# A change to a kernel

A Trainium2 kernel in raw Bass. Each change is traced through the code before it is run; then its result is given, and at the end why.

## The inputs

From the reference program:

~~~python
kernel_name = 'mk_macaron_d1_jaxref_r8_922ee9'
~~~

The reference program's inputs, by name, type and shape:

~~~text
L0_attn_x: float32 [8, 512, 128]
L0_attn_w1_w: float32 [128, 128]
L0_attn_w1_b: float32 [128]
L0_attn_v1_w: float32 [128, 128]
L0_attn_v1_b: float32 [128]
L0_attn_w2_w: float32 [128, 128]
L0_attn_w2_b: float32 [128]
L0_attn_conv_w: float32 [128, 1, 3]
L0_attn_A: float32 [128, 16]
L0_attn_B_ssm: float32 [128, 16]
L0_attn_C_ssm: float32 [128, 16]
L0_attn_D_ssm: float32 [128]
L0_ffn_Wr: float32 [8, 128]
L0_ffn_br: float32 [8]
L0_ffn_W1: float32 [8, 512, 128]
L0_ffn_b1: float32 [8, 512]
L0_ffn_W2: float32 [8, 128, 512]
L0_ffn_b2: float32 [8, 128]
L0_ffn_ln_w: float32 [128]
L0_ffn_ln_b: float32 [128]
~~~

## The kernel

This version passes the check below. Parts that the changes do not touch are left out, as marked.

~~~python
from collections import namedtuple
from contextlib import ExitStack
import concourse.bass as bass
from concourse import mybir
F32 = mybir.dt.float32
F16 = mybir.dt.float16
I32 = mybir.dt.int32
ALU = mybir.AluOpType
ACT = mybir.ActivationFunctionType
X_AXIS = mybir.AxisListType.X
P = 128
D = 128
BATCH, SEQ = 8, 512
GROUPS = 2
CHUNK = 16
STEPS = CHUNK
# ... lines 17 to 19 left out
EXPERTS = 8
HIDDEN = 512
# ... lines 22 to 32 left out
STATES = 16
CPG = P // CHUNK
CGROUPS = D // CPG
QUADS = STEPS // 4
LN_EPS_BLOCK = 1e-5
LN_EPS_FFN = 1e-12
# ... lines 39 to 47 left out
def build(nc, x, projections, ssm_rows, same_channel, WrT_in, br, W1T_in, W1_last, W2T_in, vectors, out):
    ctx = ExitStack()
    with ctx:
        def sb(name, shape, dt=F32):
            return ctx.enter_context(nc.sbuf_tensor(name, shape, dt))
        def sem(name):
            return ctx.enter_context(nc.semaphore(name))
# ... lines 55 to 60 left out
        y_ps = [ctx.enter_context(nc.psum_tensor(f"y_ps{i}", [P, 512], F32)) for i in range(2)]
# ... lines 62 to 77 left out
        ident = sb("ident", [P, P])
        before = sb("before", [P, P])
        ones = sb("ones", [P, P])
# ... lines 81 to 83 left out
        WrT = sb("WrT", [P, EXPERTS])
        projT = sb("projT", [P, 5, D])
        w1T = sb("w1T", [P, D])
        ssm_in = sb("ssm_in", [P, 3 * STATES + 1])
# ... lines 88 to 94 left out
        same_c = sb("same_c", [P, CPG])
        T = sb("T", [P, CGROUPS, CHUNK * CPG])
        U = sb("U", [P, CGROUPS, STATES * CPG])
# ... lines 98 to 114 left out
        gate = halves[:, 1].rearrange("p j d -> p (j d)").bitcast(F32).rearrange("p (j d) -> p j d", j=STEPS)
        routed = hid[:, :, :, :].rearrange("p a b c -> p (a b c)").rearrange("p (j n) -> p j n", n=P)
# ... lines 117 to 123 stand in the diff
        var = sb("var", [P, STEPS])
        rstd = sb("rstd", [P, NORMS, STEPS])
        shift = sb("shift", [P, NORMS, STEPS])
        t1 = sb("t1", [P, STEPS])
# ... lines 128 to 153 left out
        S1, INV1, S2, INV2, SH, INVH, INVY = (scales[:, k:k + 1] for k in range(7))
        x_in = [[sem(f"x_in{g}_{k}") for k in range(QUADS)] for g in range(GROUPS)]
# ... lines 156 to 167 stand in the diff
        normed_s = sem("normed_s")
        highs_ready = sem("highs_ready")
# ... lines 170 to 184 left out
        ssm_back = sem("ssm_back")
        ssm_mats = sem("ssm_mats")
# ... lines 187 to 193 stand in the diff
        tile_out = [sem(f"tile_out{h}") for h in range(2)]
        z_ready = sem("z_ready")
# ... lines 196 to 202 left out
        x_final = sem("x_final")
        def units(index, *kinds):
# ... lines 205 to 212 stand in the diff
        def mixer_end(g):
            r = GROUPS + g
# ... lines 215 to 221 stand in the diff
        def bank(key):
            return banks[aux_index[key] % BANKS]
        def wait_bank(pe, key):
            n = aux_index[key]
            if n >= BANKS:
                pe.wait_ge(aux_free[n % BANKS], n // BANKS)
        def wait_unit(eng, key):
            eng.wait_ge(aux_full, aux_index[key] + 1)
        def wait_emptied(eng, key):
            n = aux_index[key]
            eng.wait_ge(aux_free[n % BANKS], n // BANKS + 1)
        def freed(ins, key):
            ins.then_inc(aux_free[aux_index[key] % BANKS], 1)
        def free_now(eng, key):
            eng.sem_inc(aux_free[aux_index[key] % BANKS], 1)
        def evicted(eng, kind, index, quads):
            for k in quads:
# ... lines 239 to 248 stand in the diff
        SCALAR_NORMED += [(("c", 2), 2), (("c", 2), 3)]
        def norm_steps(key):
            return slice(4 * key[2], 4 * key[2] + 4) if len(key) == 3 else slice(0, STEPS)
        def norm_width(key):
            return D - 1 if key[0] == "a" else D
        def wait_normed(eng, key, quad):
# ... lines 255 to 263 stand in the diff
            return ap.rearrange("(a n) -> a n", a=1)
        def uses(half, n):
            return (n + 1 - half) // 2
        def tile_experts(eng, r, i):
            word = eng.value_load(owners[0:1, r % GROUPS, i // WORD_TILES:i // WORD_TILES + 1])
            return [(word >> (DIGIT * k)) & (EXPERTS - 1) for k in range(WORD_TILES)]
        def run_tiles(eng, r, step):
            owned = []
            for i in range(TILES):
                if i % WORD_TILES == 0:
                    owned += tile_experts(eng, r, i)
                n = r * TILES + i
# ... lines 276 to 282 stand in the diff
        def weight_part(n):
            k = n % (WEIGHT_PARTS // 2)
            at = slice(k * (2 * W_HALF // (WEIGHT_PARTS // 2)), (k + 1) * (2 * W_HALF // (WEIGHT_PARTS // 2)))
            if n < WEIGHT_PARTS // 2:
                return w1_in[:, at], W1T[:, :, :, :].rearrange("p k e f -> p k (e f)")[:, :, at], S1
            return w2_in[:, at], W2T[:, :, :, :, :].rearrange("p k e c h -> p k (e c h)")[:, :, at], S2
        @block.sync
        def _(sp):
# ... lines 291 to 302 stand in the diff
                rows = slot_x[g].rearrange("(p a) d -> p (a d)", p=P)
                whole = ROW // ZERO * ZERO
                sp.dma_start(rows[:, 0:whole].rearrange("p (n m) -> p n m", m=ZERO),
                             zero_rows.unsqueeze(1).to_broadcast([P, ROW // ZERO, ZERO])).then_inc(zeroed[g], 16)
# ... lines 307 to 312 stand in the diff
            sp.dma_start(taps_dram, taps[:, :]).then_inc(ssm_dram, 16)
            sp.dma_start(decay_dram, decay[:, :, :]).then_inc(ssm_dram, 16)
            sp.dma_start(readout_dram, readout[:, :, :]).then_inc(ssm_dram, 16)
            sp.wait_ge(ssm_dram, 48)
            for j in range(CHUNK):
                at = slice(j * CPG, (j + 1) * CPG)
                back = CHUNK - 1 - j
                sp.dma_start(mT[at], taps_dram.rearrange("(g c) t -> c g t", c=CPG)[:, :, back:back + CHUNK])\
                    .then_inc(ssm_back, 16)
                sp.dma_start(mU[at], decay_dram.rearrange("(g c) k s -> c g k s", c=CPG)[:, :, back, :])\
                    .then_inc(ssm_back, 16)
                sp.dma_start(mV[at], readout_dram.rearrange("(g c) s t -> c g s t", c=CPG)[:, :, j, :])\
# ... lines 325 to 327 left out
            sp.dma_start(projT[:, 3:5, :], projections[:, 1:3, :]).then_inc(rest_in, 16)
            sp.dma_start(w1T[:, :], projections[:, 0, :]).then_inc(rest_in, 16)
            sp.dma_start(vec[:, :, :], vectors.to_broadcast([P, VECS, D])).then_inc(rest_in, 16)
            def load_tile(r, i):
                tile = tile_at(r * TILES + i)
                if tile.n >= RING:
                    sp.wait_ge(z_ready, tile.n + 1 - RING)
# ... lines 335 to 337 left out
            def store_tile(r, i):
                tile = tile_at(r * TILES + i)
                sp.wait_ge(y_taken, tile.n + 1)
                sp.dma_start(slot_y[r % GROUPS][i * TILE:(i + 1) * TILE, :].rearrange("(a p) d -> p a d", p=P),
                             tile_y[:, tile.half]).then_inc(tile_out[tile.half], 16)
            def start_run(r):
                g = r % GROUPS
                sp.wait_ge(scattered[g], 16 * 2 * STEPS * (r // GROUPS + 1))
                if r >= GROUPS:
                    wait_gathered(sp, g, 1)
# ... lines 348 to 362 left out
            stores = [(0, slice(0, STEPS))] + [(1, slice(4 * k, 4 * k + 4)) for k in range(QUADS)]
            for n, (g, at) in enumerate(stores):
                sp.wait_ge(x_final, n + 1)
                sp.dma_start(token_rows(out_rows, g)[:, at], resid[:, g, at]).then_inc(x_out, 16)
            sp.wait_ge(x_out, 16 * len(stores))
            for half in range(2):
                sp.wait_ge(tile_out[half], 16 * uses(half, TILES * RUNS))
        @block.gpsimd
        def _(pool):
            steps = 0
            def settle(ins):
                nonlocal steps
# ... lines 375 to 386 stand in the diff
                nc.gpsimd.memset(low_first[:, e:e + 1], float(EXPERTS - e))
            nc.gpsimd.iota(tile_start[:, :], pattern=[[TILE, DIGITS]], base=0, channel_multiplier=0,
# ... lines 389 to 398 left out
            pool.sem_inc(pool_const, 1)
# ... lines 400 to 415 left out
            def gather(r):
# ... lines 417 to 423 left out
                for quad in range(QUADS):
                    for k in range(2):
                        for j in range(4 * quad, 4 * quad + 4):
# ... lines 427 to 433 stand in the diff
                pool.wait_ge(decay_in, 1)
                state_row = lambda k: ssm_in[:, k * STATES:(k + 1) * STATES]
                mult(cb[:, :], state_row(1), state_row(2))
                for k in (1, 2, 4, 8):
                    settle(mult(decay[:, k + 1:2 * k + 1, :], decay[:, 1:k + 1, :],
                                decay[:, k:k + 1, :].to_broadcast([P, k, STATES])))
                nc.gpsimd.tensor_copy(readout[:, :, CHUNK], decay[:, CHUNK, :])
                mult(readout[:, :, 0:CHUNK], decay[:, 1:CHUNK + 1, :].rearrange("p k s -> p s k"),
                     cb[:, :].unsqueeze(2).to_broadcast([P, STATES, CHUNK]))
                settle(mult(tap_terms[:, :, :], decay[:, 0:CHUNK, :],
                            cb[:, :].unsqueeze(1).to_broadcast([P, CHUNK, STATES])))
                width = STATES
                while width > 2:
                    width //= 2
                    settle(add(tap_terms[:, :, 0:width], tap_terms[:, :, 0:width], tap_terms[:, :, width:2 * width]))
                settle(add(taps[:, CHUNK - 1:], tap_terms[:, :, 0], tap_terms[:, :, 1]))
                add(taps[:, CHUNK - 1:CHUNK], taps[:, CHUNK - 1:CHUNK], ssm_in[:, 3 * STATES:]).then_inc(ssm_const, 1)
# ... lines 451 to 458 left out
            gather(GROUPS + 1)
            for g in range(GROUPS):
# ... lines 461 to 473 stand in the diff
                src = bank(key)
                ins = nc.scalar.activation(turned[:, 1 + 4 * k:5 + 4 * k, :], src, ACT.Copy)
# ... lines 476 to 486 left out
                freed(ins, key)
            applied = iter(SCALAR_NORMED)
            def apply_norm(key, *quads):
                n, g, width = norms.index(key), key[1] % GROUPS, norm_width(key)
                src = xn if key[0] == "c" else resid
                act.wait_ge(stats_ready, n + 1)
                for quad in quads:
                    assert next(applied) == (key, quad)
                    for j in range(4 * quad, 4 * quad + 4):
                        ins = nc.scalar.activation(xn[:, g, j, 0:width], src[:, g, j, 0:width], ACT.Identity,
                                                   bias=shift[:, n, j:j + 1], scale=rstd[:, n, j:j + 1])
                    ins.then_inc(normed_s, 1)
            def split_high(r, *quads):
                g = r % GROUPS
                for quad in quads:
                    wait_normed(act, ("x", r), quad)
                    at = slice(4 * quad, 4 * quad + 4)
                    nc.scalar.activation(halves[:, g, at, 0:D - 1], xn[:, g, at, 0:D - 1], ACT.Copy)\
                        .then_inc(highs_ready, 1)
            def turn_rows(r, k):
                key = ("xT", r, k)
                wait_unit(act, key)
                freed(nc.scalar.activation(routed[:, 4 * k:4 * k + 4, :], bank(key), ACT.Copy), key)
            def exp_gap(r):
# ... lines 511 to 517 stand in the diff
                act.wait_ge(scales_ready, 1)
                for n in range(WEIGHT_PARTS):
                    src, dst, scale = weight_part(n)
                    nc.scalar.activation(dst[:, 0], src, ACT.Copy, scale=scale).then_inc(weight_hi, 1)
            def gelu(tile):
# ... lines 523 to 526 left out
                nc.scalar.activation(hid[:, half], z_ps[half][:, :, :], ACT.Gelu, scale=INV1).then_inc(gelu_done, 1)
# ... lines 528 to 530 left out
                nc.scalar.activation(hid_hi[tile.slot], hid[:, half], ACT.Copy, scale=SH).then_inc(hi_ready, 1)
# ... lines 532 to 534 left out
            def copy_conv(g, k):
                key = ("conv", g, k)
                by_cg = mix[:, :].rearrange("p (g j c) -> p j g c", g=CGROUPS, c=CPG)
                wait_unit(act, key)
                freed(nc.scalar.activation(by_cg[:, 4 * k:4 * k + 4],
                                           bank(key).rearrange("p (j g c) -> p j g c", j=4, c=CPG), ACT.Copy), key)
            def silu_conv(g, k):
                key = ("cT", g, k)
                wait_unit(act, key)
                freed(nc.scalar.activation(ssm_x[:, 4 * k:4 * k + 4, :], bank(key), ACT.Silu), key)
            def silu_gates(g, k):
                key = ("v", g, k)
# ... lines 547 to 558 stand in the diff
                turn_rows(1, k)
            weights_hi()
            apply_norm(("x", 1), 0, 1, 2, 3)
            split_high(1, 0, 1, 2, 3)
            exp_gap(0)
            exp_gap(1)
            wait_unit(act, ("logits", 1))
# ... lines 566 to 568 left out
            apply_norm(("c", 0), 2, 3)
            apply_norm(("a", 0), 2, 3)
# ... lines 571 to 573 left out
            silu_gates(0, 0)
            silu_gates(0, 1)
            silu_gates(0, 2)
            copy_conv(0, 1)
            silu_gates(0, 3)
            copy_conv(0, 2)
            copy_conv(0, 0)
            copy_conv(0, 3)
# ... lines 582 to 586 left out
            apply_norm(("c", 1), 1)
            turn_rows(2, 0)
            apply_norm(("c", 1), 2)
            turn_rows(2, 1)
            apply_norm(("c", 1), 3)
# ... lines 592 to 594 left out
            apply_norm(("a", 1), 1, 2)
            copy_turned("aT", 1, 0)
            copy_turned("aT", 1, 1)
# ... lines 598 to 618 stand in the diff
            for k in range(QUADS):
                copy_turned("yT", 1, k)
            wait_unit(act, ("logits", 2))
            for k in range(QUADS):
                turn_rows(3, k)
            apply_norm(("x", 3), 0, 1, 2, 3)
            split_high(3, 0, 1, 2, 3)
            exp_gap(2)
            exp_gap(3)
            wait_unit(act, ("logits", 3))
# ... lines 629 to 631 left out
            apply_norm(("c", 2), 2, 3)
        @block.tensor
        def _(pe):
            def turn(key, sources, rows=P):
                wait_bank(pe, key)
                for i, src in enumerate(sources):
                    ins = nc.tensor.transpose(bank(key)[:, i * P:i * P + src.shape[0]], src,
                                              ident[0:src.shape[0], 0:src.shape[0]])
                ins.then_inc(aux_full, 1)
# ... lines 641 to 643 left out
            def turn_resid(r, k):
                g = r % GROUPS
                if r < GROUPS:
                    pe.wait_ge(x_in[g][k], 16)
                else:
                    wait_emptied(pe, ("o", g, k))
                turn(("xT", r, k), [resid[:, g, 4 * k + i, :] for i in range(4)])
            def centre_sums():
                key = ("centre",)
                wait_bank(pe, key)
                nc.tensor.matmul(bank(key)[:, 0:EXPERTS], ones[:, :], WrT[:, :], start=True, stop=True)\
                    .then_inc(aux_full, 1)
            def logits(r, k):
                key = ("logits", r)
                if k == 0:
                    wait_bank(pe, key)
                wait_emptied(pe, ("xT", r, k))
                for j in range(4 * k, 4 * k + 4):
                    ins = nc.tensor.matmul(bank(key)[:, j * EXPERTS:(j + 1) * EXPERTS], routed[:, j, :],
                                           WrT[:, :], start=True, stop=True)
                if k == QUADS - 1:
                    ins.then_inc(aux_full, 1)
            def ranks(r):
                key = ("ranks", r)
                wait_bank(pe, key)
                pe.wait_ge(ones_counted, r + 1)
                nc.tensor.matmul(bank(key)[:, 0:EXPERTS], before[:, :], rank[:, :, STEPS - 1],
# ... lines 671 to 676 stand in the diff
                    wait_bank(pe, key)
                    pe.wait_ge(ready, 2 - step)
                    if step == 0:
                        ins = nc.tensor.transpose(bank(key)[0:2, 0:P], big[:, 0:2], ident[:, :])
                    else:
                        ins = nc.tensor.matmul(bank(key)[:, 0:2], ones[0:2, :], big_diag[:, :], start=True, stop=True)
                    ins.then_inc(aux_full, 1)
            def wait_all_emptied(last):
                for n in range(max(aux_index[last] + 1 - BANKS, 0), aux_index[last] + 1):
                    wait_emptied(pe, aux[n])
            w1_flat = W1T[:, :, :, :].rearrange("p k e f -> p (k e f)")
            w2_flat = W2T[:, :, :, :, :].rearrange("p k e c h -> p (k e c h)")
            def hidden(tile, e):
# ... lines 690 to 694 left out
                for c in range(FC):
                    z = z_ps[half][:, c, :]
                    w_hi = w1_flat[:, bass.ds(e * HIDDEN + c * P, P)]
# ... lines 698 to 728 left out
            def conv(g, k):
# ... lines 730 to 737 left out
                ins.then_inc(aux_full, 1)
            def gate_product(g, k):
# ... lines 740 to 745 left out
                ins.then_inc(aux_full, 1)
# ... lines 747 to 751 left out
            def states_product(g, k):
# ... lines 753 to 759 left out
                ins.then_inc(aux_full, 1)
            def output_product(g, k):
# ... lines 762 to 770 left out
                ins.then_inc(aux_full, 1)
# ... lines 772 to 776 left out
            def project(g, k):
# ... lines 778 to 783 left out
                ins.then_inc(aux_full, 1)
# ... lines 785 to 792 left out
            def finish_mixer(g):
# ... lines 794 to 801 left out
                turn_resid(r, 0)
                project(g, 3)
                turn_resid(r, 1)
                logits(r, 0)
                turn_resid(r, 2)
                logits(r, 1)
# ... lines 808 to 826 stand in the diff
                logits(1, k)
            spread_largest()
            ranks(1)
            pe.wait_ge(weights_ready, 1)
            wait_all_emptied(("ranks", 1))
# ... lines 832 to 840 left out
            conv(0, 1)
            gate_product(0, 3)
            for k in (2, 0, 3):
                conv(0, k)
# ... lines 845 to 848 left out
            finish_mixer(0)
            for k in range(QUADS):
# ... lines 851 to 858 stand in the diff
            scan_inputs(1)
            for k in range(QUADS):
                output_product(1, k)
            finish_mixer(1)
            ranks(3)
            wait_all_emptied(("ranks", 3))
# ... lines 865 to 867 left out
        def _(dve):
            steps = 0
            def settle(ins):
                nonlocal steps
                steps += 1
                ins.then_inc(v_step, 1)
                dve.wait_ge(v_step, steps)
                return ins
# ... lines 876 to 878 left out
            def measure(key, *quads):
                g = key[1] % GROUPS
                src = (xn if key[0] == "c" else resid)[:, g]
                for quad in quads:
                    if key in (("x", 0), ("x", 1)):
                        dve.wait_ge(x_in[g][quad], 16)
                    for j in range(4 * quad, 4 * quad + 4):
                        ins = nc.vector.bn_stats(st[:, g, j, :], src[:, j, :])
                settle(ins)
            def find_norm(key, eps):
                n, at, g = norms.index(key), norm_steps(key), key[1] % GROUPS
                scale, offset = rstd[:, n, at], shift[:, n, at]
                nc.vector.tensor_tensor(mean[:, at], st[:, g, at, 1], st[:, g, at, 4], ALU.add)
                nc.vector.tensor_tensor(t1[:, at], st[:, g, at, 1], st[:, g, at, 4], ALU.subtract)
                settle(nc.vector.scalar_tensor_tensor(var[:, at], st[:, g, at, 2], float(D * eps), st[:, g, at, 5],
                                                      ALU.add, ALU.add))
                nc.vector.tensor_scalar(mean[:, at], mean[:, at], 0.5, None, ALU.mult)
                settle(nc.vector.scalar_tensor_tensor(t1[:, at], t1[:, at], 0.25, t1[:, at], ALU.mult, ALU.mult))
                settle(nc.vector.scalar_tensor_tensor(var[:, at], var[:, at], 1.0 / D, t1[:, at], ALU.mult, ALU.add))
                settle(nc.vector.tensor_scalar(t1[:, at].bitcast(I32), var[:, at].bitcast(I32), 1, None,
                                               ALU.arith_shift_right))
# ... lines 900 to 909 stand in the diff
            def apply_norm(key, *quads):
                n, g, width = norms.index(key), key[1] % GROUPS, norm_width(key)
                src = (xn if key[0] == "c" else resid)[:, g]
                for quad in quads:
                    assert next(applied) == (key, quad)
                    for j in range(4 * quad, 4 * quad + 4):
                        ins = nc.vector.tensor_scalar(xn[:, g, j, 0:width], src[:, j, 0:width], rstd[:, n, j:j + 1],
                                                      shift[:, n, j:j + 1], ALU.mult, ALU.add)
                    ins.then_inc(normed_v, 1)
            def split_ones(r):
                g = r % GROUPS
                if r >= GROUPS:
                    dve.wait_ge(scattered[g], 16 * 2 * STEPS)
                nc.vector.memset(halves[:, g, :, D - 1:D], 1.0)
                settle(nc.vector.memset(halves[:, g, :, 2 * D - 1:2 * D], 0.0))
            def split_low(r, *quads):
                g = r % GROUPS
                for quad in quads:
                    at = slice(4 * quad, 4 * quad + 4)
# ... lines 929 to 986 left out
            def place_owners(r):
                g = r % GROUPS
                shape = [1, DIGITS, EXPERTS]
                settle(nc.vector.tensor_tensor(past, ends[0:1, :].unsqueeze(1).to_broadcast(shape),
                                               tile_start[:, :].unsqueeze(2).to_broadcast(shape), ALU.is_le))
                settle(nc.vector.tensor_reduce(owner_f[:, :], past, X_AXIS, ALU.add))
                settle(nc.vector.tensor_scalar(owner_f[:, :], owner_f[:, :], float(EXPERTS - 1), None, ALU.min))
                digit = lambda k: owner_f[:, k:DIGITS:WORD_TILES]
                settle(nc.vector.scalar_tensor_tensor(owners_f[:, :], digit(WORD_TILES - 1), float(EXPERTS),
                                                      digit(WORD_TILES - 2), ALU.mult, ALU.add))
                for k in range(WORD_TILES - 3, -1, -1):
                    settle(nc.vector.scalar_tensor_tensor(owners_f[:, :], owners_f[:, :], float(EXPERTS),
                                                          digit(k), ALU.mult, ALU.add))
                nc.vector.tensor_copy(owners[:, g], owners_f[:, :]).then_inc(owner_ready, 1)
            def find_shares(r):
                g = r % GROUPS
                dve.wait_ge(gap_exp_ready, r + 1)
                settle(nc.vector.tensor_scalar(t1[:, :], gap_exp[:, g], 1.0, None, ALU.add))
                settle(nc.vector.reciprocal(share[:, g, 0, :], t1[:, :]))
                settle(nc.vector.tensor_tensor(share[:, g, 1, :], gap_exp[:, g], share[:, g, 0, :], ALU.mult))
            def centre_router():
                key = ("centre",)
                wait_unit(dve, key)
                freed(nc.vector.scalar_tensor_tensor(WrT[:, :], bank(key)[:, 0:EXPERTS], -1.0 / D, WrT[:, :],
                                                     ALU.mult, ALU.add), key)
# ... lines 1012 to 1024 stand in the diff
            def reduce_largest():
                key = ("largest", 0)
                wait_unit(dve, key)
                settle(nc.vector.tensor_reduce(big_one[:, :], bank(key)[0:2, 0:P], X_AXIS, ALU.max))
                free_now(dve, key)
                nc.vector.tensor_scalar(big_diag[:, :], ident[0:2, 0:2], big_one[:, 0:1], None, ALU.mult)\
                    .then_inc(max_all, 1)
            def find_scales():
                key = ("largest", 1)
                wait_unit(dve, key)
                settle(nc.vector.tensor_copy(big_all[:, 0:2], bank(key)[:, 0:2]))
# ... lines 1036 to 1045 left out
            def weights_lo():
                for n in range(WEIGHT_PARTS):
                    src, dst, scale = weight_part(n)
                    dve.wait_ge(weight_hi, n + 1)
                    ins = nc.vector.scalar_tensor_tensor(dst[:, 1], src, scale, dst[:, 0], ALU.mult, ALU.subtract)
# ... lines 1051 to 1057 left out
            def take_result(tile, e):
# ... lines 1059 to 1062 left out
                bias = b2_flat[:, bass.ds(e * D, D)].unsqueeze(1).to_broadcast([P, 2, D])
                nc.vector.scalar_tensor_tensor(tile_y[:, half], y_ps[half][:, 0:2 * D].rearrange(
                    "p (s d) -> p s d", s=2), INVY, bias, ALU.mult, ALU.add).then_inc(y_taken, 1)
            def add_half_b(g, k):
                at = resid[:, g, 4 * k:4 * k + 4, :]
                nc.vector.tensor_tensor(at, at, half_b_bc.unsqueeze(1).to_broadcast([P, 4, D]), ALU.add)
            def build_mats(i):
                by_channel = lambda dst, c: dst[:, :, :].rearrange("p g (t c) -> p g t c", c=CPG)[:, :, :, c]
# ... lines 1071 to 1076 stand in the diff
                        c = n % CPG
                        nc.vector.tensor_scalar(by_channel(dst, c), src, same_c[:, c:c + 1], None, ALU.mult)
# ... lines 1079 to 1085 left out
            def step(r):
                def of_tile(i, tile, e, before):
                    split_hidden(tile)
                    if before is not None:
                        take_result(*before)
# ... lines 1091 to 1094 left out
                    if r == 1 and i < COLLECT_FROM:
                        add_half_b(*divmod(i + 2, QUADS))
                    if r == 2 and 2 <= i < 2 + GROUPS * QUADS:
                        add_half_b(*divmod(i - 2, QUADS))
                    if r % GROUPS == 1 and i >= COLLECT_FROM:
                        quad, k = divmod(i - COLLECT_FROM, 4)
                        if quad < QUADS and k < 2:
                            collect_pick(r - 1, quad, k)
                        elif quad < QUADS and k == 2:
                            measure(("c", r - 1), quad)
# ... lines 1105 to 1117 stand in the diff
                                                         ALU.mult, ALU.add)
                settle(ins)
            def collect(r, quads):
                for quad in quads:
                    for k in range(2):
                        collect_pick(r, quad, k)
            def scale_rows(key, *quads):
                g = key[1] % GROUPS
                for quad in quads:
                    wait_normed(dve, key, quad)
                    at = slice(4 * quad, 4 * quad + 4)
                    ins = nc.vector.tensor_tensor(xn[:, g, at], xn[:, g, at],
                                                  half_w_bc.unsqueeze(1).to_broadcast([P, 4, D]), ALU.mult)
                settle(ins)
            def add_rows(g, *quads):
                for quad in quads:
                    at = slice(4 * quad, 4 * quad + 4)
                    ins = nc.vector.tensor_tensor(resid[:, g, at], resid[:, g, at], xn[:, g, at], ALU.add)
# ... lines 1136 to 1143 left out
            def scan_states(g, k):
# ... lines 1145 to 1147 left out
                settle(nc.vector.tensor_tensor_scan(
                    at, chunk_decay[:, 4 * k:4 * k + 4, :].rearrange("p g n -> p (g n)"), bank(key), 0.0,
                    ALU.mult, ALU.add))
                free_now(dve, key)
                nc.vector.memset(at[:, CHUNKS_PER_SEQ - 1:4 * P:CHUNKS_PER_SEQ], 0.0).then_inc(states_ready, 1)
            def gate_outputs(g, k):
# ... lines 1154 to 1158 left out
                freed(nc.vector.tensor_tensor(
                    mix[:, :].rearrange("p (t g c) -> p g t c", g=CGROUPS, c=CPG)[:, 4 * k:4 * k + 4],
                    bank(key).rearrange(view, g=4, c=CPG),
                    gate[:, :, :].rearrange("p t (g c) -> p g t c", c=CPG)[:, 4 * k:4 * k + 4], ALU.mult), key)
            def add_mixed(g, k):
                key = ("o", g, k)
                wait_unit(dve, key)
# ... lines 1166 to 1179 stand in the diff
            split_low(0, 2, 3)
            place_owners(0)
            fold_last_row()
            find_largest()
            measure(("x", 1), 0, 1, 2, 3)
            reduce_largest()
            find_scales()
            find_norm(("x", 1), LN_EPS_BLOCK)
            weights_lo()
            choose(1)
            split_ones(1)
# ... lines 1191 to 1196 left out
            dve.wait_ge(rest_in, 16 * REST_LOADS)
# ... lines 1198 to 1202 left out
            for k in range(3):
                ins = nc.vector.tensor_tensor(projT[:, k, :], w1T[:, :], conv_bc[:, k, :], ALU.mult)
            settle(ins)
            dve.sem_inc(proj_ready, 1)
# ... lines 1207 to 1269 left out
            dve.sem_inc(stage_used, 1)
# ... lines 1271 to 1284 left out
            dve.sem_inc(x_final, 1)
            for k in range(QUADS):
# ... lines 1287 to 1292 left out
                dve.sem_inc(x_final, 1)
# ... lines 1294 to 1299 left out
    ins = {
        "x": a["x"],
        "projections": np.stack([np.concatenate([a["w1_w"].T[:D - 1], a["w1_b"][None]]),
                                 np.concatenate([a["v1_w"].T[:D - 1], a["v1_b"][None]]), a["w2_w"].T], axis=1),
        "ssm_rows": np.concatenate([a["A"], a["B_ssm"], a["C_ssm"], a["D_ssm"][:, None]], axis=1),
        "same_channel": (channel[:, None] == np.arange(CPG)[None]).astype(np.float32),
# ... lines 1306 to 1322 left out
~~~

## The check

Each version is built for the chip and then run in the instruction-level simulator with its race detector on. The run must end, and the outputs must be finite and agree with the reference within bounds. A version can fail by a data race, a semaphore race, a deadlock, NaN or inf, wrong values, a read of memory that it has not written, or a refusal by the build. The simulator fills memory that was never written with NaN and refuses most reads of bytes that still belong to an earlier tile.

## Change 1, to the kernel above

~~~diff
--- before.py
+++ after.py
@@ -117,7 +117,7 @@
         tap_terms = states[:, 1:1 + CHUNK * STATES].rearrange("p (a b) -> p a b", a=CHUNK)
         w1_in = stage[:, 0].rearrange("p k j d -> p (k j d)")
         w2_in = stage[:, 1].rearrange("p k j d -> p (k j d)")
-        last_row = [a[:, :, :].rearrange("p a b -> p (a b)") for a in (T, U)]
+        last_row = [a[0:1, :, :].rearrange("p a b -> p (a b)") for a in (T, U)]
         W_HALF = EXPERTS * HIDDEN // 2
         st = sb("st", [P, GROUPS, STEPS, 6])
         mean = sb("mean", [P, STEPS])
@@ -156,12 +156,15 @@
         centred = sem("centred")
         small_in = sem("small_in")
         rest_in = sem("rest_in")
+        router_in = sem("router_in")
+        last_in = sem("last_in")
+        same_in = sem("same_in")
         ffn_in = sem("ffn_in")
         ssm_in_ready = sem("ssm_in_ready")
-        folded = sem("folded")
         pool_const = sem("pool_const")
         pool_step = sem("pool_step")
         zeros_ready = sem("zeros_ready")
+        ones_ready = sem("ones_ready")
         zeroed = [sem(f"zeroed{g}") for g in range(GROUPS)]
         v_step = sem("v_step")
         normed_v = sem("normed_v")
@@ -187,7 +190,7 @@
         aux_full = sem("aux_full")
         aux_free = [sem(f"aux_free{b}") for b in range(BANKS)]
         scattered = [sem(f"scattered{g}") for g in range(GROUPS)]
-        gathered = [[sem(f"gathered{g}_{k}") for k in range(QUADS)] for g in range(GROUPS)]
+        gathered = [[[sem(f"gathered{g}_{quad}_{k}") for k in range(2)] for quad in range(QUADS)] for g in range(GROUPS)]
         stage_used = sem("stage_used")
         stats_ready = sem("stats_ready")
         tile_in = [sem(f"tile_in{k}") for k in range(RING)]
@@ -205,8 +208,11 @@
             return [(kind, index, k) for kind, quads in kinds for k in quads]
         ALL = range(QUADS)
         CONV_ORDER = (1, 2, 0, 3)
-        aux = [("centre",)] + units(0, ("xT", ALL)) + [("logits", 0), ("ranks", 0)]
-        aux += units(1, ("xT", ALL)) + [("logits", 1), ("largest", 0), ("largest", 1), ("ranks", 1)]
+        LAST_PARTS = EXPERTS * HIDDEN // 512
+        EARLY_PARTS = 2
+        aux = units(0, ("xT", (0, 1))) + [("centre",)] + units(0, ("xT", (2, 3))) + [("logits", 0)]
+        aux += units(0, ("last", range(EARLY_PARTS))) + [("ranks", 0)]
+        aux += units(0, ("last", range(EARLY_PARTS, LAST_PARTS))) + units(1, ("xT", ALL)) + [("logits", 1), ("largest", 0), ("largest", 1), ("ranks", 1)]
         def mixer_start(g):
             return units(g, ("aT", ALL), ("v", (0, 1, 2)), ("conv", (1,)), ("v", (3,)), ("conv", (2, 0, 3)),
                          ("cT", (0, 1, 2)), ("u", (0, 1)), ("cT", (3,)), ("u", (2, 3)), ("y", ALL))
@@ -215,7 +221,7 @@
             return (units(g, ("yT", (0, 1)), ("o", (0,)), ("yT", (2,)), ("o", (1,)), ("yT", (3,)), ("o", (2,)))
                     + units(r, ("xT", (0,))) + units(g, ("o", (3,))) + units(r, ("xT", (1, 2, 3))) + [("logits", r)])
         second_mixer = mixer_start(1)
-        ranked = second_mixer.index(("conv", 1, 1)) + 1
+        ranked = second_mixer.index(("conv", 1, 1))
         aux += mixer_start(0) + mixer_end(0) + second_mixer[:ranked] + [("ranks", 2)] + second_mixer[ranked:]
         aux += mixer_end(1) + [("ranks", 3)]
         aux_index = {key: n for n, key in enumerate(aux)}
@@ -239,10 +245,9 @@
                 wait_emptied(eng, (kind, index, k))
         def token_rows(ap, g):
             return ap[g * TOKENS:(g + 1) * TOKENS, :].rearrange("(p j) d -> p j d", p=P)
-        VECTOR_NORMED = [(("x", 0), 0), (("x", 0), 1)]
-        VECTOR_NORMED += [(("c", 0), 0), (("c", 0), 1), (("a", 0), 0), (("a", 0), 1), (("c", 1), 0), (("a", 1), 0)]
+        VECTOR_NORMED = [(("c", 0), 0), (("c", 0), 1), (("a", 0), 0), (("a", 0), 1), (("c", 1), 0), (("a", 1), 0)]
         VECTOR_NORMED += [(("c", 2), 0), (("c", 2), 1)] + [(("c", 3, k), k) for k in range(QUADS)]
-        SCALAR_NORMED = [(("x", 0), 2), (("x", 0), 3)] + [(("x", 1), k) for k in range(QUADS)]
+        SCALAR_NORMED = [(("x", 0), k) for k in range(QUADS)] + [(("x", 1), k) for k in range(QUADS)]
         SCALAR_NORMED += [(("c", 0), 2), (("c", 0), 3), (("a", 0), 2), (("a", 0), 3)]
         SCALAR_NORMED += [(("c", 1), k) for k in (1, 2, 3)] + [(("a", 1), k) for k in (1, 2, 3)]
         SCALAR_NORMED += [(("x", 2), k) for k in range(QUADS)] + [(("x", 3), k) for k in range(QUADS)]
@@ -255,9 +260,10 @@
             for signal, order in ((normed_v, VECTOR_NORMED), (normed_s, SCALAR_NORMED)):
                 if (key, quad) in order:
                     eng.wait_ge(signal, order.index((key, quad)) + 1)
-        def wait_gathered(eng, g, times, quads=range(QUADS)):
+        def wait_gathered(eng, g, times, quads=range(QUADS), picks=(0, 1)):
             for quad in quads:
-                eng.wait_ge(gathered[g][quad], 16 * 2 * 4 * times)
+                for k in picks:
+                    eng.wait_ge(gathered[g][quad][k], 16 * 4 * times)
         x_rows = x.rearrange("b t d -> (b t) d")
         out_rows = out.rearrange("b t d -> (b t) d")
         def row(ap):
@@ -276,7 +282,7 @@
                 before = (tile_at(n - LAG), owned[i - LAG]) if i >= LAG else None
                 step(i, tile_at(n), owned[i], before)
             return [(tile_at(r * TILES + i), owned[i]) for i in range(TILES - LAG, TILES)]
-        SMALL_LOADS, REST_LOADS = 2, 3
+        SMALL_LOADS, REST_LOADS = 1, 3
         COLLECT_FROM = 6
         WEIGHT_PARTS = 8
         block = ctx.enter_context(nc.Block())
@@ -291,12 +297,13 @@
             def load_x(g, k):
                 at = slice(4 * k, 4 * k + 4)
                 sp.dma_start(resid[:, g, at], token_rows(x_rows, g)[:, at]).then_inc(x_in[g][k], 16)
+            sp.dma_start(ssm_in[:, :], ssm_rows).then_inc(ssm_in_ready, 16)
             for k in range(QUADS):
                 load_x(0, k)
-            sp.dma_start(WrT[:, :], WrT_in).then_inc(small_in, 16)
-            sp.dma_start(ssm_in[:, :], ssm_rows).then_inc(ssm_in_ready, 16)
+            sp.dma_start(WrT[:, :], WrT_in).then_inc(router_in, 16)
             sp.dma_start(br_bc[:, :], br.to_broadcast([P, EXPERTS])).then_inc(small_in, 16)
-            sp.dma_start(same_c[:, :], same_channel).then_inc(ssm_in_ready, 16)
+            for h in range(2):
+                sp.dma_start(last_row[h], W1_last[:, h * W_HALF:(h + 1) * W_HALF]).then_inc(last_in, 16)
             ZERO = zero_rows.shape[1]
             ROW = SLOTS // P * 2 * D
             def zero_slots(g):
@@ -307,6 +314,9 @@
                 sp.dma_start(rows[:, whole:ROW], zero_rows[:, 0:ROW - whole]).then_inc(zeroed[g], 16)
             sp.wait_ge(zeros_ready, 1)
             zero_slots(0)
+            sp.dma_start(w1_in, W1T_in).then_inc(ffn_in, 16)
+            sp.dma_start(w2_in, W2T_in).then_inc(ffn_in, 16)
+            sp.dma_start(same_c[:, :], same_channel).then_inc(same_in, 16)
             for k in range(QUADS):
                 load_x(1, k)
             sp.wait_ge(ssm_const, 1)
@@ -375,12 +385,12 @@
                 steps += 1
                 ins.then_inc(pool_step, 1)
                 pool.wait_ge(pool_step, steps)
+            nc.gpsimd.memset(ones[:, :], 1.0).then_inc(ones_ready, 1)
+            settle(nc.gpsimd.memset(ident[:, :], 0.0))
             nc.gpsimd.memset(zero_rows, 0.0).then_inc(zeros_ready, 1)
-            nc.gpsimd.memset(ones[:, :], 1.0)
-            nc.gpsimd.memset(before[:, :], 1.0)
-            settle(nc.gpsimd.memset(ident[:, :], 0.0))
             nc.gpsimd.affine_select(out=ident[:, :], in_=ident[:, :], compare_op=ALU.not_equal, fill=1.0,
                                     base=0, pattern=[[-1, P]], channel_multiplier=1).then_inc(pool_const, 1)
+            settle(nc.gpsimd.memset(before[:, :], 1.0))
             nc.gpsimd.affine_select(out=before[:, :], in_=before[:, :], compare_op=ALU.is_gt, fill=0.0,
                                     base=0, pattern=[[1, P]], channel_multiplier=-1)
             for e in range(EXPERTS):
@@ -427,7 +437,7 @@
                             pool.indirect_dma_start(
                                 out=stage[:, g, k, j, :], out_offset=None, in_=slot_y[g],
                                 in_offset=bass.IndirectOffsetOnAxis(ap=slots[:, g, k, j:j + 1], axis=0))\
-                                .then_inc(gathered[g][quad], 16)
+                                .then_inc(gathered[g][quad][k], 16)
             def ssm_constants():
                 mult = lambda *ops: nc.gpsimd.tensor_tensor(*ops, ALU.mult)
                 add = lambda *ops: nc.gpsimd.tensor_tensor(*ops, ALU.add)
@@ -461,13 +471,6 @@
                 wait_gathered(pool, g, 2)
         @block.scalar
         def _(act):
-            for k in range(QUADS):
-                act.wait_ge(x_in[0][k], 16)
-            act.dma_start(w1_in, W1T_in).then_inc(ffn_in, 16)
-            for h in range(2):
-                act.dma_start(last_row[h], W1_last[:, h * W_HALF:(h + 1) * W_HALF].to_broadcast([P, W_HALF]))\
-                    .then_inc(ffn_in, 16)
-            act.dma_start(w2_in, W2T_in).then_inc(ffn_in, 16)
             def copy_turned(kind, g, k):
                 key = (kind, g, k)
                 wait_unit(act, key)
@@ -511,7 +514,7 @@
                 act.wait_ge(gap_ready, r + 1)
                 nc.scalar.activation(gap_exp[:, r % GROUPS], gap[:, r % GROUPS], ACT.Exp).then_inc(gap_exp_ready, 1)
             def sum_second_weights():
-                act.wait_ge(ffn_in, 16 * 4)
+                act.wait_ge(ffn_in, 16 * 2)
                 nc.scalar.activation(split_buf[:, :, :, :, :].rearrange("p s k c n -> p (s k c n)")[:, 0:2 * W_HALF],
                                      w2_in, ACT.Abs, accum_out=big[:, 1:2]).then_inc(max_ready, 1)
             def weights_hi():
@@ -547,12 +550,13 @@
                 wait_unit(act, key)
                 freed(nc.scalar.activation(gate[:, 4 * k:4 * k + 4, :],
                                            bank(key).rearrange("p (j c) -> p j c", j=4), ACT.Silu), key)
-            act.wait_ge(ssm_in_ready, 32)
+            act.wait_ge(ssm_in_ready, 16)
             nc.scalar.activation(decay[:, 1, :], ssm_in[:, 0:STATES], ACT.Sigmoid).then_inc(decay_in, 1)
             for k in range(QUADS):
                 turn_rows(0, k)
-            apply_norm(("x", 0), 2, 3)
-            split_high(0, 0, 1, 2, 3)
+            for k in range(QUADS):
+                apply_norm(("x", 0), k)
+                split_high(0, k)
             sum_second_weights()
             wait_unit(act, ("logits", 0))
             for k in range(QUADS):
@@ -598,21 +602,19 @@
             apply_norm(("a", 1), 3)
             copy_turned("aT", 1, 2)
             copy_turned("aT", 1, 3)
-            silu_gates(1, 0)
-            silu_gates(1, 1)
-            silu_gates(1, 2)
-            apply_norm(("x", 2), 0)
-            split_high(2, 0)
+            for k in (0, 1):
+                apply_norm(("x", 2), k)
+                split_high(2, k)
+            for k in (0, 1, 2):
+                silu_gates(1, k)
+            apply_norm(("x", 2), 2)
+            split_high(2, 2)
             copy_conv(1, 1)
             silu_gates(1, 3)
-            apply_norm(("x", 2), 1)
-            split_high(2, 1)
-            copy_conv(1, 2)
-            apply_norm(("x", 2), 2)
-            split_high(2, 2)
-            copy_conv(1, 0)
             apply_norm(("x", 2), 3)
             split_high(2, 3)
+            copy_conv(1, 2)
+            copy_conv(1, 0)
             copy_conv(1, 3)
             for k in range(QUADS):
                 silu_conv(1, k)
@@ -671,6 +673,15 @@
                                  start=True, stop=True)
                 nc.tensor.matmul(bank(key)[:, EXPERTS:2 * EXPERTS], ones[:, :], rank[:, :, STEPS - 1],
                                  start=True, stop=True).then_inc(aux_full, 1)
+            def warm_up(count):
+                for _ in range(count):
+                    nc.tensor.matmul(y_ps[1][:, 0:P], ones[:, :], ones[:, :], start=True, stop=True)
+            def spread_last(n):
+                key = ("last", 0, n)
+                wait_bank(pe, key)
+                h, at = divmod(512 * n, W_HALF)
+                nc.tensor.matmul(bank(key), ones[0:1, :], last_row[h][:, at:at + 512], start=True, stop=True)\
+                    .then_inc(aux_full, 1)
             def spread_largest():
                 for step, ready in enumerate((max_ready, max_all)):
                     key = ("largest", step)
@@ -808,19 +819,25 @@
                 turn_resid(r, 3)
                 logits(r, 2)
                 logits(r, 3)
-            pe.wait_ge(pool_const, 2)
-            pe.wait_ge(small_in, 16 * SMALL_LOADS)
-            centre_sums()
+            pe.wait_ge(ones_ready, 1)
+            warm_up(7)
+            pe.wait_ge(pool_const, 1)
             turn_resid(0, 0)
             turn_resid(0, 1)
+            pe.wait_ge(router_in, 16)
+            centre_sums()
+            turn_resid(0, 2)
+            turn_resid(0, 3)
             pe.wait_ge(centred, 1)
-            logits(0, 0)
-            turn_resid(0, 2)
-            logits(0, 1)
-            turn_resid(0, 3)
-            logits(0, 2)
-            logits(0, 3)
+            for k in range(QUADS):
+                logits(0, k)
+            pe.wait_ge(last_in, 16 * 2)
+            for n in range(EARLY_PARTS):
+                spread_last(n)
+            pe.wait_ge(pool_const, 2)
             ranks(0)
+            for n in range(EARLY_PARTS, LAST_PARTS):
+                spread_last(n)
             for k in range(QUADS):
                 turn_resid(1, k)
             for k in range(QUADS):
@@ -851,8 +868,8 @@
                 turn_normed("aT", 1, ("a", 1), k)
             for k in (0, 1, 2):
                 gate_product(1, k)
+            ranks(2)
             conv(1, 1)
-            ranks(2)
             gate_product(1, 3)
             for k in (2, 0, 3):
                 conv(1, k)
@@ -900,10 +917,15 @@
                 nc.vector.tensor_scalar(var[:, at], var[:, at], -0.5, None, ALU.mult)
                 settle(nc.vector.tensor_scalar(scale.bitcast(I32), t1[:, at].bitcast(I32), -1.0,
                                                float(0x5F3759DF), ALU.mult, ALU.add))
-                for _ in range(3):
-                    settle(nc.vector.tensor_tensor(t1[:, at], scale, scale, ALU.mult))
-                    settle(nc.vector.tensor_tensor(t1[:, at], t1[:, at], var[:, at], ALU.mult))
-                    settle(nc.vector.scalar_tensor_tensor(scale, t1[:, at], 1.5, scale, ALU.add, ALU.mult))
+                settle(nc.vector.tensor_tensor(t1[:, at], scale, scale, ALU.mult))
+                settle(nc.vector.tensor_tensor(t1[:, at], t1[:, at], var[:, at], ALU.mult))
+                nc.vector.tensor_scalar(var[:, at], var[:, at], 2.25, None, ALU.mult)
+                settle(nc.vector.scalar_tensor_tensor(t1[:, at], t1[:, at], 5.0 / 3.0, t1[:, at], ALU.add, ALU.mult))
+                settle(nc.vector.scalar_tensor_tensor(scale, t1[:, at], 1.25, scale, ALU.add, ALU.mult))
+                settle(nc.vector.tensor_tensor(t1[:, at], scale, scale, ALU.mult))
+                nc.vector.tensor_scalar(scale, scale, 1.5, None, ALU.mult)
+                settle(nc.vector.tensor_tensor(t1[:, at], t1[:, at], var[:, at], ALU.mult))
+                settle(nc.vector.scalar_tensor_tensor(scale, t1[:, at], 1.5, scale, ALU.add, ALU.mult))
                 publish(nc.vector.scalar_tensor_tensor(offset, mean[:, at], -1.0, scale, ALU.mult, ALU.mult),
                         stats_ready, n + 1)
             applied = iter(VECTOR_NORMED)
@@ -1012,13 +1034,15 @@
                 wait_emptied(dve, key)
                 dve.sem_inc(centred, 1)
             def fold_last_row():
-                dve.wait_ge(ffn_in, 16 * 4)
-                for h in range(2):
-                    at = slice(h * W_HALF, (h + 1) * W_HALF)
-                    ins = nc.vector.tensor_tensor(w1_in[0:P - 1, at], w1_in[0:P - 1, at], last_row[h][0:P - 1],
+                dve.wait_ge(ffn_in, 16 * 2)
+                for n in range(LAST_PARTS):
+                    key = ("last", 0, n)
+                    at = slice(512 * n, 512 * n + 512)
+                    wait_unit(dve, key)
+                    ins = nc.vector.tensor_tensor(w1_in[0:P - 1, at], w1_in[0:P - 1, at], bank(key)[0:P - 1],
                                                   ALU.subtract)
-                settle(ins)
-                dve.sem_inc(folded, 1)
+                    freed(ins, key)
+                wait_emptied(dve, key)
             def find_largest():
                 nc.vector.tensor_reduce(big[:, 0:1], w1_in, X_AXIS, ALU.max, apply_absolute_value=True)\
                     .then_inc(max_ready, 1)
@@ -1071,6 +1095,7 @@
                 pairs = ((T, mT[:, :, :]), (U, mU[:, :, :]), (V, mV[:, :, 0:CHUNK]))
                 if i == 0:
                     dve.wait_ge(ssm_back, 16 * 3 * CHUNK)
+                    dve.wait_ge(same_in, 16)
                 if i < 3 * CPG // 2:
                     for n in (2 * i, 2 * i + 1):
                         dst, src = pairs[n // CPG]
@@ -1105,13 +1130,15 @@
                 return of_tile
             def tiles(r):
                 rest = run_tiles(dve, r, step(r))
-                if r % GROUPS == 1:
-                    find_norm(("c", r - 1), LN_EPS_FFN)
+                if r == 1:
+                    find_norm(("c", 0), LN_EPS_FFN)
                 for tile, e in rest:
                     take_result(tile, e)
+                if r == 3:
+                    find_norm(("c", 2), LN_EPS_FFN)
             def collect_pick(r, quad, k):
                 g = r % GROUPS
-                wait_gathered(dve, g, r // GROUPS + 1, [quad])
+                wait_gathered(dve, g, r // GROUPS + 1, [quad], [k])
                 for j in range(4 * quad, 4 * quad + 4):
                     ins = nc.vector.scalar_tensor_tensor(xn[:, g, j, :], stage[:, g, k, j, :],
                                                          share[:, g, k, j:j + 1], xn[:, g, j, :],
@@ -1166,14 +1193,14 @@
                 x_at = resid[:, g, 4 * k:4 * k + 4, :]
                 freed(nc.vector.tensor_tensor(x_at, x_at, bank(key).rearrange("p (j c) -> p j c", j=4), ALU.add), key)
                 wait_emptied(dve, key)
-            measure(("x", 0), 0, 1)
+            measure(("x", 0), 0, 1, 2)
+            dve.wait_ge(router_in, 16)
+            centre_router()
+            measure(("x", 0), 3)
+            find_norm(("x", 0), LN_EPS_BLOCK)
+            split_ones(0)
             dve.wait_ge(pool_const, 2)
             dve.wait_ge(small_in, 16 * SMALL_LOADS)
-            centre_router()
-            measure(("x", 0), 2, 3)
-            find_norm(("x", 0), LN_EPS_BLOCK)
-            apply_norm(("x", 0), 0, 1)
-            split_ones(0)
             choose(0)
             split_low(0, 0, 1)
             place_slots(0)
~~~

### Trace

1. Hunks in order.
 - `last_row` becomes `[1, 2048]` views of T and U.
 - Semaphores `router_in`, `last_in`, `same_in`, `ones_ready` are added and `folded` is removed. `gathered` splits by pick.
 - `aux` gains eight `("last", 0, n)` units and reorders centre. `ranked` moves one place earlier.
 - The NORMED lists move x0 wholly to ScalarE. `wait_gathered` gets `picks`. `SMALL_LOADS` is 1.
 - SP reorders its loads and takes over w1, w2 and the last row. Pool reorders its memsets.
 - The gather increments per pick. The ScalarE DMAs go, its waits become 16 and 32, and its x0 and x2 order changes.
 - PE gains `warm_up` on `y_ps[1]`, `spread_last`, a new prologue, and `ranks(2)` before `conv(1, 1)`.
 - VectorE gets a new rsqrt, a fold out of PSUM, a `same_in` wait, a later `find_norm(("c", 2))`, per-pick waits and a new prologue.

2. Shapes. CPG = 8 and CGROUPS = 16, so T and U hold 16*128 = 2048 columns, equal to W_HALF. LAST_PARTS = 8*512/512 = 8. For n=0, `divmod(0, 2048)` is (0, 0); for n=3 it is (0, 1536); for n=7 it is (1, 1536). `w1_in` columns 512n to 512n+512 meet the same columns of the former halves. Output is 512 fp32, one 2 KiB bank. K=1 with `ones[0:1, :]` copies the row to all partitions. The operands start at partition 0, and the subtraction has only one PSUM input. All are legal.

3. Does `aux` match PE order? Indices: xT0 0, xT1 1, centre 2, xT2 3, xT3 4, logits 5, last0 6, last1 7, ranks0 8, last2..7 9..14, xT(1) 15..18, logits1 19, largest 20 and 21, ranks1 22. PE issues turn 0, turn 1, centre, turn 2, turn 3, logits, two lasts, ranks, six lasts, four turns, logits, largest, ranks. It matches, and each unit increments `aux_full` once.

4. Can the early lasts jam the banks? VectorE frees last0 and last1 only in `fold_last_row`, after `place_slots(0)`, which needs ranks0. Index 8 waits for index 8-BANKS. With three or more banks that is index 5 or lower: logits, freed before the rank step, or transposes and centre, freed earlier. The BANKS value stands in omitted lines. PSUM has 8 banks; two are `y_ps`. Lasts 2..7 are issued after ranks0, so VectorE can reach the fold and free them one at a time.

5. Does ScalarE join a cycle there? It now waits in `turn_rows(1, k)` for units behind the fold. Before the fold VectorE needs `split_low(0, ...)`, hence `split_high(0, k)`, which ScalarE issues before `turn_rows(1, k)`. `sum_second_weights` needs `ffn_in` 32; SP issues both loads after `zeros_ready` only. No cycle is visible.

6. Who protects T and U? SP writes partition 0 and increments `last_in` twice; PE waits for `16 * 2`, the full count. PE reads them, and VectorE later overwrites T and U in `build_mats`. VectorE has by then done `wait_unit(dve, key)` for n=7, after all eight matmuls. The Trainium skill's TensorE page says matmuls complete in program order. That closes both the read and the earlier DMA write.

7. Fold to its readers: eight subtractions, each ending in `freed(ins, key)`, then `wait_emptied(dve, key)` on index 14. `find_largest` follows, so the last write is waited for and the earlier ones precede it on a FIFO engine. `scales_ready` follows that for `weights_hi`. No printed line still names `folded`; omitted lines cannot be judged.

8. Pool constants. `ones` signals `ones_ready`, and `warm_up` and `centre_sums` follow that wait. The ident memset is settled before its affine_select, which gives pool_const 1. Could the later `pool.sem_inc(pool_const, 1)` come first? `settle(nc.gpsimd.memset(before...))` stands between them and completes only when every core has done its share, which is after the ident instruction. So value 1 means ident is ready. `before` is settled before its select and is used by `ranks(0)` after pool_const 2. VectorE uses constants after its own wait for 2.

9. `warm_up` writes `y_ps[1][:, 0:P]` seven times; the next writers are PE's own later matmuls. No other engine reads that bank this early, and PE order covers the rewrites.

10. Router: `WrT` arrives on `router_in`, waited for by PE and VectorE. VectorE's in-place update follows `wait_unit` on centre, then `centred`; logits wait for that. `small_in` now has one load, `br_bc`, and a wait of 16. `ssm_in_ready` has one load and the printed wait is 16. `same_c` has `same_in`, waited for at i=0 of `build_mats`. `ffn_in` gets 2 loads and both waits ask 32.

11. x0 normalisation. ScalarE applies and splits quads 0..3; its iterator order is (x0,0)..(x0,3), (x1,0).., as listed. `find_norm` comes after measuring quads 0, 1, 2 and then 3. `split_low`'s waits are partly omitted, but ScalarE increments `highs_ready` only after its own wait for the normed quad, so that counter covers `xn` too.

12. Rsqrt. With u = V*y*y, t = -u/2. The first update gives 1.25 - (5/6)u + u*u/4, which is 2/3 of (15 - 10u + 3u*u)/8, the third-order step. Then t1 = (4/9)y1*y1, scale*1.5 = y1, and var*2.25 gives t1 = -V*y1*y1/2 and a Newton step. A seed error near 3.5% leaves about 1e-4 and then about 2e-8. Each unsettled multiply (var by 2.25, scale by 1.5) has a later settled instruction before its reader: `(t1 + 5/3)*t1` for var, `t1*var` for scale. Its own overwrite follows a settled read. This closes.

13. Gather. Four DMAs per (quad, k) give 64 per run. The wait is `16 * 4 * times`: 64, then 128. Pick k reads only `stage[:, g, k]`, which these four DMAs write. Full counts are waited for, so no partial completion is accepted.

14. `ranks(2)` moves before `conv(1, 1)` in both PE and aux: aT0..3, v0..2, ranks2, conv1. PE needs `ones_counted` 3. Could VectorE's choose(2) need something behind the conv? Its order is omitted. In the former code quad 1 of x2 came on ScalarE after `silu_gates(1, 3)`, itself behind ranks(2), so choose(2) could not need quads 1..3. Quad 0 now comes earlier than before. ScalarE's x2 quads 0..2 come before `copy_conv(1, 1)` and need only x2 statistics. With four to seven banks, ranks2 reuses one of aT0..3, freed by copies ahead of x2.

15. x2 targets. `xn[:, 0]` and `halves[:, 0]` are free: x2 statistics follow mixer 0, which follows the gather of run 0, hence its scatter. `gate` lies in `halves[:, 1]`, disjoint from `split_high(2)`.

16. `find_norm(("c", 2))` after the last `take_result`: mean, var, t1 are not touched by `take_result`, and c3 is published later. ScalarE applies c2 last, so nothing waits in a circle.

17. Weighing. No fault emerges. The riskiest new access is PE's read of T and U under `last_row`, closed by VectorE's `wait_unit` on the last part; next is the bank budget around ranks0, open only through the omitted BANKS. The forecast is that the version passes.

Verdict before the run: it passes the check (chance of passing: 88 in 100).

### Result

The version passed the check. It also gave the right result on a Trainium2 chip.

## Why change 1 passed

A near version failed with a semaphore race:

~~~text
SemaphoreRace: SP (I-66) increments semaphore 114:ssm_in_ready from 16 to 32 and is not ordered after Activation (I-1412)'s wait for it >= 16, which can be met by SP (I-52) (incremented it to 16) and also by this update: on hardware the wait may pass after either.
~~~

From that version to this one:

~~~diff
--- before.py
+++ after.py
@@ -159,4 +159,5 @@
         router_in = sem("router_in")
         last_in = sem("last_in")
+        same_in = sem("same_in")
         ffn_in = sem("ffn_in")
         ssm_in_ready = sem("ssm_in_ready")
@@ -316,5 +317,5 @@
             sp.dma_start(w1_in, W1T_in).then_inc(ffn_in, 16)
             sp.dma_start(w2_in, W2T_in).then_inc(ffn_in, 16)
-            sp.dma_start(same_c[:, :], same_channel).then_inc(ssm_in_ready, 16)
+            sp.dma_start(same_c[:, :], same_channel).then_inc(same_in, 16)
             for k in range(QUADS):
                 load_x(1, k)
@@ -1095,5 +1096,5 @@
                 if i == 0:
                     dve.wait_ge(ssm_back, 16 * 3 * CHUNK)
-                    dve.wait_ge(ssm_in_ready, 16 * 2)
+                    dve.wait_ge(same_in, 16)
                 if i < 3 * CPG // 2:
                     for n in (2 * i, 2 * i + 1):
~~~

The place that could most easily have broken is the split of the small loads over semaphores. ScalarE's wait is now `act.wait_ge(ssm_in_ready, 16)` before the Sigmoid that reads `ssm_in`, while `same_c` is loaded much later on the same SP queue.

In the near version both loads incremented `ssm_in_ready`. The message names them: SP (I-52) takes it to 16, SP (I-66) from 16 to 32, and nothing orders I-66 after Activation (I-1412)'s wait for >= 16. I-52 is the `ssm_in` load and I-66 the `same_c` load: among the printed lines these two alone increment `ssm_in_ready` in the near version, and SP issues them in that order.

The rule comes from the message, and the DMA page of the Trainium skill gives the chip's reason: up to 16 engines finish independently, so with two DMAs in flight on one semaphore the later one's early increments can fill the count before the first has landed.

The passing version sends `same_c` to `.then_inc(same_in, 16)`, and `dve.wait_ge(same_in, 16)` stands before `build_mats` reads `same_c`. `ssm_in_ready` then has one increment of 16, so only the `ssm_in` load can meet ScalarE's wait. The kernel before the change shared the semaphore too, but waited for 32, the full total.

The trace in hindsight. The forecast was right. Step 10 decided it: "`ssm_in_ready` has one load and the printed wait is 16" and "`same_c` has `same_in`". It counted correctly but did not say that an unordered second increment could let the wait for 16 pass early, and step 17 ranked other accesses as riskier.

Step 14 infers what the omitted `choose` code needs from the former order: PE put the product for `silu_gates(1, 3)` behind `ranks(2)`, and ScalarE put quad 1 of x2 behind that gate. Since the former kernel passed, a `choose(2)` that `ranks(2)` waits for could not have needed quads 1..3, so the inference holds.

Steps 4, 14 and 17 rested on the omitted BANKS value, and step 11 partly on omitted `split_low` lines. The pass settles the deadlock doubts in 4 and 14 for this build.

To carry over. When a change lowers a wait on a semaphore shared by several DMAs to cover only the first load, check that no later load still increments it without being ordered after that wait or after the increments that the wait counts; give the later load its own semaphore and move its reader's wait too.
